# A change to a kernel

A Trainium2 kernel in raw Bass. Each change is traced through the code before it is run; then its result is given, and at the end why.

## The inputs

From the reference program:

~~~python
kernel_name = 'mk_decoder_postln_d4_seqx_r4_945b3a'
~~~

The reference program's inputs, by name, type and shape:

~~~text
x: float32 [16, 128, 256]
ctx_1024: float32 [16, 128, 256]
L0_attn_qkv_w: float32 [256, 768]
L0_attn_qkv_b: float32 [768]
L0_attn_out_w: float32 [256, 256]
L0_attn_out_b: float32 [256]
L0_attn_proj: float32 [16, 16, 64]
L0_xattn_Wq: float32 [256, 256]
L0_xattn_Wk: float32 [256, 256]
L0_xattn_Wv: float32 [256, 256]
L0_ffn_ln1_w: float32 [256]
L0_ffn_ln1_b: float32 [256]
L0_ffn_in_proj_w: float32 [768, 256]
L0_ffn_in_proj_b: float32 [768]
L0_ffn_out_proj_w: float32 [256, 256]
L0_ffn_out_proj_b: float32 [256]
L0_ffn_ln2_w: float32 [256]
L0_ffn_ln2_b: float32 [256]
L0_ffn_router_w: float32 [8, 256]
L0_ffn_w1: float32 [8, 256, 512]
L0_ffn_w2: float32 [8, 512, 256]
L1_attn_norm_w: float32 [256]
L1_attn_Wq: float32 [256, 256]
L1_attn_Wk: float32 [256, 128]
L1_attn_Wv: float32 [256, 128]
L1_attn_Wo: float32 [256, 256]
L1_attn_gate: float32 []
L1_attn_log_temperature: float32 []
L1_xattn_w: float32 [1, 1, 256]
L1_xattn_u: float32 [1, 1, 256]
L1_ffn_wr: float32 [256]
L1_ffn_br: float32 []
L1_ffn_W1: float32 [8, 256, 1024]
L1_ffn_b1: float32 [8, 1024]
L1_ffn_W2: float32 [8, 1024, 256]
L1_ffn_b2: float32 [8, 256]
L2_attn_qkv_w: float32 [256, 768]
L2_attn_c1: float32 []
L2_attn_c2: float32 []
L2_attn_conv1_w: float32 [4, 1, 3]
L2_attn_gn_g: float32 [4]
L2_attn_gn_b: float32 [4]
L2_attn_conv2_w: float32 [1, 4, 3]
L2_attn_conv2_b: float32 [1]
L2_attn_ch_w1: float32 [256, 64]
L2_attn_ch_b1: float32 [64]
L2_attn_ch_w2: float32 [64, 256]
L2_attn_ch_b2: float32 [256]
L2_attn_proj_w: float32 [256, 256]
L2_attn_proj_b: float32 [256]
L2_xattn_Wq: float32 [256, 256]
L2_xattn_bq: float32 [256]
L2_xattn_Wk: float32 [256, 256]
L2_xattn_bk: float32 [256]
L2_xattn_Wv: float32 [256, 256]
L2_xattn_bv: float32 [256]
L2_xattn_Wo: float32 [256, 256]
L2_xattn_bo: float32 [256]
L2_ffn_router_w: float32 [8, 256]
L2_ffn_router_bias: float32 [8]
L2_ffn_sw1: float32 [256, 512]
L2_ffn_sw3: float32 [256, 512]
L2_ffn_sw2: float32 [512, 256]
L2_ffn_ew1: float32 [8, 256, 256]
L2_ffn_ew2: float32 [8, 256, 256]
L3_attn_in_proj_w: float32 [1024, 256]
L3_attn_conv_w: float32 [512, 1, 4]
L3_attn_conv_b: float32 [512]
L3_attn_x_proj_w: float32 [544, 512]
L3_attn_dt_proj_w: float32 [512, 512]
L3_attn_dt_proj_b: float32 [512]
L3_attn_A_log: float32 [512, 16]
L3_attn_D: float32 [512]
L3_attn_out_proj_w: float32 [256, 512]
L3_ffn_k0: bool [512, 1024]
L3_ffn_k1: bool [1024, 1024]
L3_ffn_k2: bool [1024, 256]
L3_ffn_s0: float32 []
L3_ffn_s1: float32 []
L3_ffn_s2: float32 []
~~~

## The kernel

This version passes the check below. Parts that the changes do not touch are left out, as marked.

~~~python
from contextlib import ExitStack
import concourse.bass as bass
from concourse import mybir
F32 = mybir.dt.float32
BF16 = mybir.dt.bfloat16
F32R = mybir.dt.float32r
I32 = mybir.dt.int32
U8 = mybir.dt.uint8
ALU = mybir.AluOpType
ACT = mybir.ActivationFunctionType
AX_X = mybir.AxisListType.X
P = 128
NB = 4
# ... lines 14 to 68 left out
        self.before = sb("earlier_expert", [P, EXPERTS * EXPERTS])
# ... lines 70 to 107 left out
def tiles(ap, k):
    return ap.rearrange("p (k n) -> p k n", k=k)
def seq(b):
    return slice(b * P, (b + 1) * P)
# ... lines 112 to 191 left out
class Norms:
# ... lines 193 to 198 left out
    def root(self, chain, g):
        nc, of = self.net.nc, slice(NB * g, NB * (g + 1))
# ... lines 201 to 407 left out
def of_group(g):
    return slice(NB * g, NB * (g + 1))
# ... lines 410 to 427 left out
    kind, of = (("x", g - 2), ("c", g - 1), ("y", g - 1), ("", -1))[b]
# ... lines 429 to 550 left out
def l0_attn(net, prefetch):
    nc = net.nc
    w = net.weights("l0_attn")
    wqk, wv, wo = tiles(w["wqk"], FT), tiles(w["wv"], FT), tiles(w["wo"], FT)
    proj = tiles(w["proj"], 8)
# ... lines 556 to 558 left out
    def pair_cols(i):
        return slice((i % 2) * W, (i % 2 + 1) * W)
# ... lines 561 to 564 left out
        of = (("x", (k - 8) // 2), ("y", (k - 4) // 2)) if k % 2 == 0 else (("v", k // 2 + 1), ("c", (k - 3) // 2))
# ... lines 566 to 569 left out
    with ExitStack() as sub:
# ... lines 571 to 577 left out
        slots_sb = [tiles(net.r[:, 2 * i:2 * i + 2, :].rearrange("p b d -> p (b d)"), 4) for i in range(2)]
# ... lines 579 to 589 left out
        with nc.Block() as block:
# ... lines 591 to 600 left out
            def _(pe):
# ... lines 602 to 644 left out
                def score(k):
                    src, at = prime[k // 2 % 2], seq(k % 2)
                    for u in range(2):
                        for i in range(4):
                            for j in range(2):
                                of = slice(64 * j, 64 * j + 64)
# ... lines 651 to 815 left out
def l0_xattn(net, prefetch):
    nc = net.nc
    w = net.weights("l0_xattn")
    wq, wk, wv = (tiles(w[n], FT) for n in ("wq", "wk", "wv"))
# ... lines 820 to 904 left out
def l0_ffn_attention(net, prefetch):
    nc = net.nc
    w = net.weights("l0_ffn_attention")
    wq, wk, wv, wo = (tiles(w[n], FT) for n in ("wq", "wk", "wv", "wo"))
    with ExitStack() as sub:
# ... lines 910 to 912 left out
        router = tiles(net.weights("l0_ffn_experts")["router"], FT)
        net.weights("l0_ffn_attention")
        route = net.routing
# ... lines 916 to 929 left out
        before, after = Norms(net, sb, "h", h_root), Norms(net, sb, "x", rstd_ready)
        cT = tiles(net.r[:].rearrange("p b d -> p (b d)"), FT)
        normed = net.normed_all
        last = NB * (GROUPS - 1)
        with nc.Block() as block:
# ... lines 935 to 940 left out
            def _(pe):
# ... lines 942 to 946 left out
                def work(out, kind, g, i):
                    xT = net.xT_all[:, g, :, :]
                    if kind in "hx":
                        pe.wait_ge(h_ready if kind == "h" else x_ready, NB * (g + 1))
                        return turn(out, normed[:, NB * g:NB * (g + 1), :], g, i)
# ... lines 952 to 968 left out
                    if kind == "count":
                        return route.count_pe(pe, out, of_group(g))
# ... lines 971 to 997 left out
            def _(dve):
                chain = Chain(dve, dve_steps)
                def take(src, kind, g, i):
# ... lines 1001 to 1005 left out
                    if kind == "y":
                        x1 = normed[:, NB * g + 2 * i:NB * g + 2 * i + 2, :]
# ... lines 1008 to 1015 left out
                    if kind == "count":
                        return route.take_dve(src, of_group(g))
# ... lines 1018 to 1020 left out
                def shift(g):
                    heads.wait_taken(dve, heads.number["keys", g, 0])
                    chain(nc.vector.reduce_max(mx[:, of_group(g)], prob[:], AX_X))
                    nc.vector.tensor_tensor(prob[:], prob[:], mx[:, of_group(g)].unsqueeze(2).broadcast_to(
                        [P, NB, EXPERTS]), ALU.subtract).then_inc(shifted_ready, 1)
                def choose(g):
                    of, tt = of_group(g), nc.vector.tensor_tensor
                    dve.wait_ge(weighed, g + 1)
                    chain(nc.vector.reduce_sum(total[:, of], prob[:], AX_X))
                    chain(nc.vector.reciprocal(total[:, of], total[:, of]))
                    chain(tt(prob[:], prob[:], total[:, of].unsqueeze(2).broadcast_to([P, NB, EXPERTS]), ALU.mult))
                    ranks_dve(net, chain, prob[:], greater[:], equal[:])
                def mark(g):
                    of, tt = of_group(g), nc.vector.tensor_tensor
                    mark_dve(net, chain, chosen[:], greater[:], equal[:], ranks[:])
                    chain(tt(route.gates[:, of, :], prob[:], chosen[:], ALU.mult))
                    chain(nc.vector.tensor_copy(route.mask[:, of, :], chosen[:]))
                    route.sofar_dve(chain, of)
                def place(g):
                    heads.wait_taken(dve, heads.number["count", g, 0])
                    route.slots_dve(chain, of_group(g))
                    if g == GROUPS - 1:
                        route.table_dve(chain)
                        nc.vector.engine_nop().then_inc(table_ready, 1)
                def first_norm(g):
                    dve.wait_ge(net.x_back[0][g], 16 * NB)
                    for n in range(NB * g, NB * (g + 1)):
                        before.take(chain, n, net.x_all[:, n, :])
                    before.root(chain, g)
                def rest(k):
                    g, b = divmod(k, NB)
                    if b == 0 and g + 2 < GROUPS:
                        first_norm(g + 2)
                    for of in routed_in(k, "shift"):
                        shift(of)
                    if b == 2 and 1 <= g <= GROUPS:
                        dve.wait_ge(heads.taken_dve, heads.dve_upto[heads.number["y", g - 1, 1]])
                        nc.vector.engine_nop().then_inc(x1_ready, 1)
                        for n in range(NB * (g - 1), NB * g):
                            after.take(chain, n, normed[:, n, :])
                        after.root(chain, g - 1)
                    if b == 2 and g == GROUPS:
                        dve.wait_ge(base_ready, GROUPS)
                        dve.wait_ge(x_ready, last)
                        for n in range(last, SEQUENCES):
                            after.normalise(nc.vector, dve.wait_ge, n, normed[:, n, :], normed[:, n, :], x_ready)
                    for kind, do in (("place", place), ("choose", choose), ("mark", mark),
                                     ("weigh", lambda of: route.weights_dve(chain, of_group(of)))):
                        for of in routed_in(k, kind):
                            do(of)
                route.clear_dve(chain)
                dve.wait_ge(net.ready["l0_ffn_attention"], 16)
                for g in range(2):
                    first_norm(g)
                    for n in range(NB * g, NB * (g + 1)):
                        before.normalise(nc.vector, dve.wait_ge, n, normed[:, n, :], net.x_all[:, n, :], h_ready)
                heads.run_dve(dve, chain, take, rest)
            @block.gpsimd
            def _(pool):
                tt = nc.gpsimd.tensor_tensor
                def with_bias(g):
                    heads.wait_taken(pool, heads.number["h", g, 1])
                    pool.wait_ge(net.x_back[0][g], 16 * NB)
                    of = slice(NB * g, NB * (g + 1))
                    tt(normed[:, of, :], net.x_all[:, of, :], w["bo"].unsqueeze(1).broadcast_to([P, NB, D]),
                       ALU.add).then_inc(xb_ready, 1)
                def base(g):
                    pool.wait_ge(x1_ready, g + 1)
                    of = slice(NB * g, NB * (g + 1))
                    tt(net.x_all[:, of, :], net.x_all[:, of, :], normed[:, of, :], ALU.add).then_inc(base_ready, 1)
                heads.run_pool()
                pool.wait_ge(net.ready["l0_ffn_attention"], 16)
                with_bias(0)
                with_bias(1)
                for n in range(2 * NB, 3 * NB):
                    before.normalise(nc.gpsimd, pool.wait_ge, n, normed[:, n, :], net.x_all[:, n, :], h_ready)
                with_bias(2)
                for n in range(last, SEQUENCES):
                    before.normalise(nc.gpsimd, pool.wait_ge, n, normed[:, n, :], net.x_all[:, n, :], h_ready)
                for g in range(2, GROUPS):
                    base(g - 2)
                    pool.wait_ge(base_ready, g - 1)
                    for n in range(NB * (g - 2), NB * (g - 1)):
                        after.normalise(nc.gpsimd, pool.wait_ge, n, normed[:, n, :], normed[:, n, :], x_ready)
                    if g == 2:
                        with_bias(GROUPS - 1)
                route.scatter_pool(pool, normed, of_group(0))
                base(GROUPS - 2)
# ... lines 1109 to 1116 stand in the diff
    net.end_sublayer()
def ranks_dve(net, chain, key, greater, equal):
    nc, n = net.nc, key.shape[1]
    shape = [P, n, EXPERTS, EXPERTS]
    other = key.unsqueeze(2).broadcast_to(shape)
    own = key.unsqueeze(3).broadcast_to(shape)
    chain.step(nc.vector.tensor_tensor(greater, other, own, ALU.is_gt))
    chain(nc.vector.tensor_tensor(equal, other, own, ALU.is_equal))
    chain(nc.vector.tensor_tensor(equal.rearrange("p b e o -> p b (e o)"),
                                  equal.rearrange("p b e o -> p b (e o)"),
                                  net.before[:].unsqueeze(1).broadcast_to([P, n, EXPERTS * EXPERTS]),
                                  ALU.mult))
def mark_dve(net, chain, chosen, greater, equal, rank):
    nc = net.nc
    chain(nc.vector.tensor_tensor(greater, greater, equal, ALU.add))
    chain(nc.vector.reduce_sum(rank, greater, AX_X))
    chain(nc.vector.tensor_scalar(chosen, rank, 2.0, None, ALU.is_lt))
def floor_dve(nc, chain, out, src, whole, above):
    chain(nc.vector.tensor_copy(whole, src))
    chain(nc.vector.tensor_tensor(above, whole, src, ALU.is_gt))
    chain(nc.vector.tensor_tensor(out, whole, above, ALU.subtract))
class Routing:
    def __init__(self, net, sb, name, top_k):
        self.net, self.top_k, self.cols = net, top_k, EXPERT_COLS[name]
        self.tiles, self.tile = TILE_COUNTS[name], TILE_ROWS[name]
        wide = [P, SEQUENCES, EXPERTS]
        self.mask = sb("chosen_mask", wide, BF16)
        self.sofar = sb("chosen_so_far", [P, GROUPS + 1, EXPERTS], BF16)
        self.of_round = sb("chosen_in_round", [P, EXPERTS])
        self.rank, self.gates, self.picked = (sb(n, wide) for n in ("slots", "gates", "picked"))
        self.slot = [sb(f"slot{k}", [P, SEQUENCES]) for k in range(top_k)]
        self.slot_no = [sb(f"slot_number{k}", [P, SEQUENCES], I32) for k in range(top_k)]
        self.weight = [sb(f"slot_gate{k}", [P, SEQUENCES]) for k in range(top_k)]
        self.counts, self.need, self.upto, self.part = (sb(n, [P, EXPERTS]) for n in (
            "counts", "tiles_needed", "tiles_up_to", "part"))
        self.whole = sb("whole_tiles", [P, EXPERTS], I32)
        table_room = net.ctx_room[1][:].rearrange("p b d -> p (b d)")[:, NB * D - 320:].bitcast(BF16)
        self.past = [table_room[:, i * 320:i * 320 + self.tiles * EXPERTS].rearrange("p (t e) -> p t e", t=self.tiles)
                     for i in range(2)]
        self.expert, self.first, self.row = (sb(n, [P, self.tiles]) for n in ("tile_expert", "tile_first", "tile_row"))
        self.table = sb("tile_table", [P, 2, self.tiles], I32)
        self.scattered = net.scattered
        self.rows_moved = net.rows_moved
        net.rows_moved += top_k
    def begin(self, signals):
        self.mask_ready, self.slots_ready = signals
        self.rounds = {}
    def round(self, of):
        return self.rounds.setdefault((of.start, of.stop), len(self.rounds) + 1)
    def clear_dve(self, chain):
        chain(self.net.nc.vector.memset(self.sofar[:, 0, :], 0.0))
    def sofar_dve(self, chain, of):
        nc, r = self.net.nc, self.round(of)
        nc.vector.engine_nop().then_inc(self.mask_ready, 1)
        if of.stop < SEQUENCES:
            chain(nc.vector.reduce_sum(self.of_round[:], self.mask[:, of, :].rearrange("p b e -> p e b"), AX_X))
            chain(nc.vector.tensor_tensor(self.sofar[:, r, :], self.sofar[:, r - 1, :], self.of_round[:], ALU.add))
    def count_pe(self, pe, bank, of):
        pe.wait_ge(self.mask_ready, self.round(of))
        m, ones, r = of.stop - of.start, self.net.ones[:], self.round(of)
        end = m + (of.stop == SEQUENCES)
        def from_tile(ap, first):
            return (bank[:, first * EXPERTS:end * EXPERTS].rearrange("p (b e) -> p b e", e=EXPERTS),
                    ap.unsqueeze(1).broadcast_to([P, end - first, EXPERTS]))
        out, before = from_tile(self.sofar[:, r - 1, :], 0)
        pe.matmul(out, ones, before, start=True, stop=False)
        for n in range(end - 1):
            out, chosen = from_tile(self.mask[:, of.start + n, :], n + 1)
            pe.matmul(out, ones, chosen, start=False, stop=False)
        return pe.matmul(bank[:, 0:m * EXPERTS], self.net.earlier[:],
                         self.mask[:, of, :].rearrange("p b e -> p (b e)"), start=False, stop=True)
    def take_dve(self, bank, of):
        nc, m = self.net.nc, of.stop - of.start
        ins = nc.vector.tensor_tensor(self.rank[:, of, :],
                                      bank[:, 0:m * EXPERTS].rearrange("p (b e) -> p b e", b=m),
                                      self.net.slot0[:].unsqueeze(1).broadcast_to([P, m, EXPERTS]), ALU.add)
        if of.stop == SEQUENCES:
            ins = nc.vector.tensor_copy(self.counts[:], bank[:, m * EXPERTS:(m + 1) * EXPERTS])
        return ins
    def slots_dve(self, chain, of):
        nc, m = self.net.nc, of.stop - of.start
        tt = nc.vector.tensor_tensor
        rank, mask, gates = self.rank[:, of, :], self.mask[:, of, :], self.gates[:, of, :]
        chain(tt(rank, rank, mask, ALU.mult))
        if self.top_k == 1:
            chain(nc.vector.reduce_sum(self.slot[0][:, of], rank, AX_X))
            nc.vector.tensor_copy(self.slot_no[0][:, of], self.slot[0][:, of]).then_inc(self.slots_ready, 1)
            return
        low, high = (self.slot[k][:, of] for k in range(2))
        chain(nc.vector.reduce_max(high, rank, AX_X))
        chain(nc.vector.tensor_copy(self.slot_no[1][:, of], high))
        chain(nc.vector.reduce_sum(low, rank, AX_X))
        chain(tt(low, low, high, ALU.subtract))
        nc.vector.tensor_copy(self.slot_no[0][:, of], low).then_inc(self.slots_ready, 1)
    def weights_dve(self, chain, of):
        nc, m = self.net.nc, of.stop - of.start
        tt = nc.vector.tensor_tensor
        rank, mask, gates, picked = (a[:, of, :] for a in (self.rank, self.mask, self.gates, self.picked))
        for k in range(2):
            chain(tt(picked, rank, self.slot[k][:, of].unsqueeze(2).broadcast_to([P, m, EXPERTS]), ALU.is_equal))
            chain(tt(picked, picked, mask, ALU.mult))
            chain(tt(picked, picked, gates, ALU.mult))
            chain(nc.vector.reduce_sum(self.weight[k][:, of], picked, AX_X))
    def table_dve(self, chain):
        net, nc = self.net, self.net.nc
        tt, ts = nc.vector.tensor_tensor, nc.vector.tensor_scalar
        need, upto, part = self.need[:], self.upto[:], self.part[:]
        chain(ts(upto, self.counts[:], 1.0 / self.tile, (self.tile - 1.0) / self.tile, ALU.mult, ALU.add))
        floor_dve(nc, chain, need, upto, self.whole[:], part)
        chain(nc.vector.tensor_copy(upto, need))
        for k in (1, 2, 4):
            chain(nc.vector.tensor_copy(part, upto))
            chain(tt(upto[:, k:], part[:, k:], part[:, 0:EXPERTS - k], ALU.add))
        shape = [P, self.tiles, EXPERTS]
        number = net.tile_no[:, 0:self.tiles]
        chain(tt(self.past[0], number.unsqueeze(2).broadcast_to(shape), upto.unsqueeze(1).broadcast_to(shape),
                 ALU.is_ge))
        chain(nc.vector.reduce_sum(self.expert[:], self.past[0], AX_X))
        chain(tt(self.past[1], self.past[0], need.unsqueeze(1).broadcast_to(shape), ALU.mult))
        chain(nc.vector.reduce_sum(self.first[:], self.past[1], AX_X))
        chain(tt(self.first[:], number, self.first[:], ALU.subtract))
        chain(ts(self.first[:], self.first[:], float(self.tile), None, ALU.mult))
        chain(ts(self.row[:], self.expert[:], float(ROWS), None, ALU.mult))
        chain(tt(self.row[:], self.row[:], self.first[:], ALU.add))
        chain(nc.vector.tensor_copy(self.table[:, 0, :], self.row[:]))
        chain(ts(self.expert[:], self.expert[:], EXPERTS - 1.0, float(self.cols), ALU.min, ALU.mult))
        chain(nc.vector.tensor_copy(self.table[:, 1, :], self.expert[:]))
    def scatter_pool(self, pool, source, of):
        net, nc = self.net, self.net.nc
        if self.round(of) == 1:
            pool.wait_ge(net.slots_zeroed, 16 * (EXPERTS + 1))
        pool.wait_ge(self.slots_ready, self.round(of))
        for n in range(of.start, of.stop):
            for k in range(self.top_k):
                nc.gpsimd.indirect_dma_start(
                    net.slots_dram, bass.IndirectOffsetOnAxis(ap=self.slot_no[k][:, n:n + 1], axis=0),
                    source[:, n, :], None).then_inc(self.scattered, 16)
def first_weights(net, name):
    room = net.xT_all[:].rearrange("p g f t -> p (g f t)")
    if name == "l0_ffn_experts":
        return [(room[:, 2048 * t:2048 * (t + 1)], None) for t in range(2)], 32
    if name == "l1_ffn":
        return [(room[:, 0:4096], net.ctx_room[0][:].rearrange("p b d -> p (b d)")[:, 0:8 + D])], 64
    return [], 0
def load_first_weights(sp, net, name):
    params, table, cols = net.params[name + "_experts"], net.routing.table, EXPERT_COLS[name]
    for t, (both, biases) in enumerate(first_weights(net, name)[0]):
        n = both.shape[1]
        at = sp.value_load(table[0:1, 1, t:t + 1], min_val=0, max_val=(EXPERTS - 1) * cols)
        sp.dma_start(both, params[:, bass.ds(at, n)]).then_inc(net.first_weights, 16)
        if biases is not None:
            sp.dma_start(biases, params[:, n:][:, bass.ds(at, cols - n)]).then_inc(net.first_weights, 16)
class Sparse:
    XT, HIDDEN, OUT = (0, 1), (2, 3, 4, 7), (5, 6)
    def __init__(self, net, sub, name, signals, routing, n_hidden, func, rooms, scale=None, bias=False):
        top_k = routing.top_k
        self.net, self.name, self.top_k, self.n, self.func = net, name, top_k, n_hidden, func
        self.rooms, self.x_rooms, self.scale, self.bias = rooms, min(rooms, 4) if TILE_ROWS[name] > P else rooms, scale, bias
        self.tiles, self.tile = TILE_COUNTS[name], TILE_ROWS[name]
        self.first, self.first_ready = first_weights(net, name)
        self.blocks, self.per_bank = self.tile // P, min(512 // self.tile, n_hidden)
        (self.xT_in_psum, self.xT_ready, self.hidden_in_psum, self.hidden_ready, self.out_in_psum,
         self.out_ready) = signals[4:10]
        self.y_rooms = 2 if self.blocks > 1 else 4
        at = 10 + self.y_rooms
        self.stored, self.x_loaded = signals[10:at], signals[at:at + self.x_rooms]
        self.w_loaded = signals[at + self.x_rooms:at + self.x_rooms + rooms]
        assert len(self.w_loaded) == rooms
        self.scattered, self.gathered = net.scattered, net.gathered
        self.rows_moved = routing.rows_moved
        self.cols = EXPERT_COLS[name]
        self.slot_no, self.weight, self.table = routing.slot_no, routing.weight, routing.table
        sb = net.scratch(sub)
        self.xt = [sb(f"tile_x{i}", [P, self.blocks, D]) for i in range(self.x_rooms)]
        room = sb("tile_weights", [P, rooms * self.cols])
        self.w = [room[:, i * self.cols:(i + 1) * self.cols] for i in range(rooms)]
        self.xT = [sb(f"tile_xT{i}", [P, FT, self.tile]) for i in range(2)]
        self.hidden = [sb(f"hidden{i}", [P, n_hidden, self.tile]) for i in range(2)]
        self.y = [net.r[:, i:i + 1, :] if self.blocks == 1 else sb(f"tile_y{i}", [P, self.blocks, D])
                  for i in range(self.y_rooms)]
    def weights_of(self, t):
        if t < len(self.first):
            return self.first[t]
        room, both = self.w[self.room_of(t)], 2 * self.n * D
        return room[:, 0:both], room[:, both:]
    def room_of(self, t):
        return (t - len(self.first)) % self.rooms
    def w1(self, t):
        return tiles(self.weights_of(t)[0][:, 0:self.n * D], FT)
    def w2(self, t):
        return tiles(self.weights_of(t)[0][:, self.n * D:2 * self.n * D], self.n)
    def b1(self, t, m):
        return self.weights_of(t)[1][:, m:m + 1]
    def b2(self, t):
        return self.weights_of(t)[1][:, self.n:self.n + D]
    def tile_rows(self, row):
        return self.net.slots_dram[bass.ds(row, self.tile), :].rearrange("(j p) d -> p j d", p=P)
    def run_sp(self, sp, at_tile={}):
        net = self.net
        row = {}
        def load_x(t):
            if t >= self.x_rooms:
                sp.wait_ge(self.xT_in_psum, t - self.x_rooms + 1)
            row[t] = sp.value_load(self.table[0:1, 0, t:t + 1], min_val=0,
                                   max_val=EXPERTS * ROWS + (self.tiles - 1) * self.tile)
            sp.dma_start(self.xt[t % self.x_rooms][:], self.tile_rows(row[t])).then_inc(
                self.x_loaded[t % self.x_rooms], 16)
        def load_w(t):
            if t < len(self.first):
                return
            if t >= len(self.first) + self.rooms:
                sp.wait_ge(self.out_in_psum, t - self.rooms + 1)
                if self.bias:
                    sp.wait_ge(self.out_ready, t - self.rooms + 1)
            at = sp.value_load(self.table[0:1, 1, t:t + 1], min_val=0, max_val=(EXPERTS - 1) * self.cols)
            sp.dma_start(self.w[self.room_of(t)],
# ... lines 1333 to 1341 left out
        for t in range(self.tiles):
            if t + early < self.tiles:
# ... lines 1344 to 1350 left out
    def wait_stored(self, engine):
        for i in range(self.y_rooms):
            engine.wait_ge(self.stored[i], 16 * ((self.tiles - 1 - i) // self.y_rooms + 1))
    def run_pe(self, pe):
# ... lines 1355 to 1391 left out
        for t in range(self.tiles):
            if t + 1 < self.tiles:
                hidden(t + 1)
            if t + 2 < self.tiles:
                turn(t + 2)
            out(t)
    def run_act(self, act):
        net, units, per = self.net, self.n // self.per_bank, self.per_bank
        for t in range(self.tiles):
# ... lines 1401 to 1414 left out
    def run_dve(self, dve):
# ... lines 1416 to 1429 left out
        for t in range(self.tiles):
            if t + 2 < self.tiles:
# ... lines 1432 to 1517 left out
        homes, route = Homes(net), net.routing
# ... lines 1519 to 1545 left out
class Turns:
    LN2, LN1, NEW, RMS = slice(0, 4), slice(4, 8), slice(8, 12), slice(12, 16)
# ... lines 1548 to 1561 left out
        of = ((self.LN2, i - 2), (self.LN1, i - 1), (self.NEW, i + 2), (self.RMS, i + 2))
# ... lines 1563 to 1565 left out
    def roots(self, chain, i):
# ... lines 1567 to 1575 left out
        of = slice(measured[0].start, measured[-1].stop)
        chain(ts(self.var[:, r, of], var[:, of], EPS, None, ALU.add))
        new, rms, every = self.NEW, self.RMS, slice(members[0].start, members[-1].stop)
# ... lines 1579 to 1593 left out
def l1_attn(net, prefetch):
    nc = net.nc
    w = net.weights("l1_attn")
    wq, wkv, wo = (tiles(w[n], FT) for n in ("wq", "wkv", "wo"))
    with ExitStack() as sub:
# ... lines 1599 to 1622 left out
        route = net.routing
# ... lines 1624 to 1626 left out
        ROUNDS, COUNT = [of_group(g) for g in range(GROUPS)], 7
# ... lines 1628 to 1633 left out
        with nc.Block() as block:
# ... lines 1635 to 1645 left out
            def _(pe):
# ... lines 1647 to 1676 left out
                def four(u, lhs_tile, rhs_tile, mask, done, shift):
# ... lines 1678 to 1688 left out
                    for a in range(4):
                        b, i = 2 * u + a // 2, a % 2
                        for j in range(2):
                            rows = slice(HD * j, HD * (j + 1))
# ... lines 1693 to 1858 left out
            def _(dve):
# ... lines 1860 to 1917 left out
                def second(g):
                    dve.wait_ge(gate_ready, g + 1)
                    dve.wait_ge(wkv_in_psum, g + 1)
                    for i in range(2):
                        of = slice(2 * i, 2 * i + 2)
# ... lines 1923 to 1994 left out
            def _(pool):
# ... lines 1996 to 2001 left out
                for of in ROUNDS:
                    pool.wait_ge(x2_ready, of.stop)
                    route.scatter_pool(pool, net.x_all, of)
# ... lines 2005 to 2026 left out
def l2_attn(net, prefetch):
    nc = net.nc
    w = net.weights("l2_attn")
    wqk, wv, wo, ch_w1 = (tiles(w[n], FT) for n in ("wqk", "wv", "wo", "ch_w1"))
    c1, c2, conv2_b = w["c1"], w["c2"], w["conv2_b"]
    ROWS = slice(0, CT_)
    with ExitStack() as sub:
# ... lines 2034 to 2065 left out
        with nc.Block() as block:
# ... lines 2067 to 2153 left out
            def _(act):
                def arrive(g):
                    of = slice(NB * g, NB * (g + 1))
# ... lines 2157 to 2216 left out
            def _(dve):
                chain = Chain(dve, dve_steps)
                tt, ts, stt = nc.vector.tensor_tensor, nc.vector.tensor_scalar, nc.vector.scalar_tensor_tensor
                def arrive(g):
                    of = slice(NB * g, NB * (g + 1))
# ... lines 2222 to 2338 left out
def l2_xattn(net, prefetch):
    nc = net.nc
    router = tiles(net.weights("l2_ffn")["router"], FT)
    w = net.weights("l2_xattn")
    wq, wk, wv, wo = (tiles(w[n], FT) for n in ("wq", "wk", "wv", "wo"))
    with ExitStack() as sub:
# ... lines 2345 to 2352 left out
        cT = tiles(net.r[:].rearrange("p b d -> p (b d)"), FT)
# ... lines 2354 to 2448 left out
def l2_ffn(net, prefetch):
    nc = net.nc
    w = net.weights("l2_ffn")
    router, sw1, sw3, sw2 = tiles(w["router"], FT), tiles(w["sw1"], FT), tiles(w["sw3"], FT), tiles(w["sw2"], 4)
    with ExitStack() as sub:
# ... lines 2454 to 2457 left out
        route = Routing(net, sb, "l2_ffn", 2)
# ... lines 2459 to 2461 left out
        gates, every = route.gates, slice(0, SEQUENCES)
# ... lines 2463 to 2466 left out
        base = tiles(net.xT_all[:].rearrange("p g f t -> p (g f t)"), SEQUENCES)
# ... lines 2468 to 2475 left out
        with nc.Block() as block:
# ... lines 2477 to 2593 left out
            def _(pool):
                route.scatter_pool(pool, net.x_all, every)
# ... lines 2596 to 2622 left out
class StepWeights:
    BANKS = (2, 3, 6, 7)
    def __init__(self, net, signals):
# ... lines 2626 to 2631 left out
        self.rank, self.dt = tiles(w["w_rank"], DT_), tiles(w["w_dt"], DT_)
# ... lines 2633 to 2655 left out
def l3_attn(net, prefetch):
    nc = net.nc
    w = net.weights("l3_attn")
    w_in, w_bc, w_out = tiles(w["w_in"], FT), tiles(w["w_bc"], DT_), tiles(w["w_out"], DT_)
    w_step = tiles(w["w_rank"], DT_)
    taps = w["w_dt"].rearrange("p (m k n) -> p m k n", m=DT_, k=TAPS)
    total = GROUPS * UNITS
    with ExitStack() as sub:
# ... lines 2664 to 2679 left out
        x_in = tiles(spare[:, 0:DT_ * T], DT_)
# ... lines 2681 to 2689 left out
        base = tiles(net.xT_all[:].rearrange("p g f t -> p (g f t)"), SEQUENCES)
# ... lines 2691 to 2711 left out
        with nc.Block() as block:
# ... lines 2713 to 3001 left out
            def _(dve):
# ... lines 3003 to 3051 left out
                def first_steps():
                    of = slice(0, 2)
# ... lines 3054 to 3180 left out
def l3_xattn(net, prefetch):
    nc = net.nc
    net.stage = "l3_xattn"
    with ExitStack() as sub:
# ... lines 3185 to 3193 left out
        with nc.Block() as block:
# ... lines 3195 to 3241 left out
            def _(act):
# ... lines 3243 to 3248 left out
                def root(g):
                    of = slice(NB * g, NB * (g + 1))
# ... lines 3251 to 3267 left out
            def _(dve):
# ... lines 3269 to 3272 left out
                for g in range(GROUPS):
                    of = slice(NB * g, NB * (g + 1))
# ... lines 3275 to 3306 left out
def l3_ffn(net, prefetch):
    nc = net.nc
    w = net.weights("l3_ffn")
    with ExitStack() as sub:
# ... lines 3311 to 3320 left out
        k0, k1, k2 = tiles(bits[:, 0:4096], 4), tiles(bits[:, 4096:4096 + 8192], 8), tiles(bits[:, 4096 + 8192:BITS], 8)
# ... lines 3322 to 3478 left out
def decoder(nc, x, ctx, out, params, cols, consts):
    with ExitStack() as cx:
# ... lines 3481 to 3634 left out
        with ExitStack() as early:
# ... lines 3636 to 3644 left out
            with ExitStack() as first:
                net.normed_all = first.enter_context(nc.sbuf_tensor("normed", [P, SEQUENCES, D], F32))
# ... lines 3647 to 3798 left out
        "before": np.tile(np.tril(np.ones((EXPERTS, EXPERTS), np.float32), -1).reshape(1, -1), (P, 1)),
# ... lines 3800 to 3809 left out
~~~

## The check

Each version is built for the chip and then run in the instruction-level simulator with its race detector on. The run must end, and the outputs must be finite and agree with the reference within bounds. A version can fail by a data race, a semaphore race, a deadlock, NaN or inf, wrong values, a read of memory that it has not written, or a refusal by the build. The simulator fills memory that was never written with NaN and refuses most reads of bytes that still belong to an earlier tile. The race detector takes semaphore waits and drains, with what follows from them, as order. Queue order serves between TensorE's matmuls and transposes, except in the row-tile case below; on another engine it does not order a compute instruction's write after an earlier compute instruction's read, whatever the distance. It also counts as data races, when nothing orders them, two engines on one PSUM bank and 32-partition quadrant, reads included; two matmuls from different row tiles of one tiling mode into one bank and quadrant; and two Pool instructions in which different Q7 cores both read or both write the same 16 partitions, the cores being counted from each operand's start partition. A wait on an engine's compute instruction covers its earlier compute instructions. Most reads of SBUF or PSUM bytes last written under another tensor's name are refused, padding included.

## Change 1, to the kernel above

~~~diff
--- before.py
+++ after.py
@@ -1109,8 +1109,9 @@
                 pool.wait_ge(base_ready, GROUPS - 1)
                 for n in range(NB * (GROUPS - 2), last):
                     after.normalise(nc.gpsimd, pool.wait_ge, n, normed[:, n, :], normed[:, n, :], x_ready)
-                route.scatter_pool(pool, normed, of_group(1))
+                route.scatter_pool(pool, normed, slice(NB, NB + 1))
                 base(GROUPS - 1)
+                route.scatter_pool(pool, normed, slice(NB + 1, 2 * NB))
                 pool.wait_ge(x_ready, SEQUENCES)
                 for g in range(2, GROUPS):
                     route.scatter_pool(pool, normed, of_group(g))
~~~

### Trace

1. The single hunk, in order. Pool's `route.scatter_pool(pool, normed, of_group(1))` becomes `route.scatter_pool(pool, normed, slice(NB, NB + 1))`, which covers row 4. `base(GROUPS - 1)` stays. A new `route.scatter_pool(pool, normed, slice(NB + 1, 2 * NB))` covers rows 5 to 7. Touched: reads of `normed` and `slot_no`, indirect writes to `net.slots_dram`, increments of `scattered`, the wait on `slots_ready`, and the dictionary `rounds`.

2. Group count. The code handles n in 0..7 on DVE (`for g in range(2)`), then on Pool `range(2 * NB, 3 * NB)` and `range(last, SEQUENCES)` with `last = NB * (GROUPS - 1)`. Biases run `with_bias(0)`, (1), (2) and `with_bias(GROUPS - 1)`. This fits GROUPS = 4 and SEQUENCES = 16, with `of_group` giving (0,4), (4,8), (8,12), (12,16).

3. Coverage of rows. Old: rows 4..7, `top_k` DMAs each. New: row 4, then 5, 6, 7. The same number of DMAs and the same `then_inc(self.scattered, 16)` total result. No row is lost or doubled, so later counts on `scattered` would match if all of them were issued.

4. Does the second piece come too late for anything it reads? `base(3)` writes `net.x_all[:, 12:16, :]` and reads `normed` rows 12..15. The scatter source is `normed` rows 5..7, normalised in an earlier loop. The two areas are disjoint, so the move itself creates no data conflict with `base(3)`.

5. What does the scatter wait on? `pool.wait_ge(self.slots_ready, self.round(of))`. The target is not derived from row numbers but from `self.rounds.setdefault((of.start, of.stop), len(self.rounds) + 1)`. An unseen pair of bounds gets a fresh number, one past the current dictionary length. (4,5) and (5,8) are pairs that no other printed call uses.

6. Registration by the time Pool's body is traced. The printed order of block bodies is pe, then dve, then gpsimd. PE calls `route.count_pe(pe, out, of_group(g))`, whose first line calls `self.round(of)`; DVE calls `route.sofar_dve(chain, of)` per group through `mark`. So (0,4), (4,8), (8,12), (12,16) hold 1, 2, 3, 4 before the Pool body. Then `scatter_pool(..., of_group(0))` looks up 1 and waits for slots_ready >= 1. The call with (4,5) creates 5. The call with (5,8) creates 6. The later of_group(2) and of_group(3) look up 3 and 4.

7. How high does `slots_ready` go? Only `slots_dve` increments it: either branch of `top_k` ends in exactly one `.then_inc(self.slots_ready, 1)`. It is called by `place(g)` as `route.slots_dve(chain, of_group(g))`, once per group. First trip 1, middle trip 2 or 3, last trip 4. No printed line adds a fifth increment, and the passing code's own targets 1 to 4 agree with that count.

8. Does the guard for round 1 change? `if self.round(of) == 1` is met only by of_group(0), already called earlier in Pool. The `slots_zeroed` wait stays in place.

9. Could the body order be otherwise, with Pool registered first? Then (0,4)=1, (4,5)=2, (5,8)=3, (8,12)=4, (12,16)=5, and of_group(3) would wait for 5 against a top of 4. That order would fail too, so the forecast of a failure does not depend on it.

10. Following the stall. Pool stops at `wait_ge(slots_ready, 5)` ahead of `base(GROUPS - 1)`. So `base_ready` stays at 3. DVE at `b == 2 and g == GROUPS` runs `dve.wait_ge(base_ready, GROUPS)`, needing 4, and stops too. Even if DVE finished every `place`, the value would end at 4, so Pool is never released. The later scatters behind that wait are never issued.

11. Weighing. The rows, source and counts of the split are sound, and steps 3 and 4 give no race. The wait of step 6 exceeds everything step 7 can deliver, on every schedule, and is met at the first piece before any altered DMA starts. The operands are of the kinds already used, so a build refusal has no printed ground. The forecast is a hang with Pool waiting for 5 on `slots_ready`.

Verdict before the run: it deadlocks (chance of passing: 3 in 100).

### Result

The version deadlocked.

~~~text
DeadlockException: Deadlock detected!
simulate(): machine quiescent with 15 timeline(s) still parked — deadlock:
  Core 0: ACT is stuck at I-5895 (Activation, kernel.py:990): signal10 (Sem110) is 63 and must be >= 64. PL I-22082 (TensorTensor, kernel.py:3091) would add 1, but comes 415 instructions after I-6790, where PL is stuck; 153 more instructions would add to it.
  Core 0: DVE is stuck at I-6528 (EventSemaphore, just before kernel.py:210): signal18 (Sem118) is 3 and must be >= 4. PL I-6796 (TensorTensor, kernel.py:1090) would add 1, but comes 4 instructions after I-6790, where PL is stuck; 294 more instructions would add to it.
  Core 0: PL is stuck at I-6790 (RegisterMove, just before kernel.py:1252): signal25 (Sem125) is 2 and must be >= 5. SP I-7086 (DMACopy, kernel.py:1333) would add 16, but comes 86 instructions after I-4074, where SP is stuck; 47 more instructions
~~~

## Trying a fix

Step 6 found this fault. PL's line shows signal25, evidently `slots_ready`, at 2 and needing 5, the number minted for `(4,5)`; PL's line is cut afterwards. Each piece must keep its own rows but wait for group 1's round, hence a separate row argument.

~~~diff
--- before.py
+++ after.py
@@ -1110,7 +1110,7 @@
                 for n in range(NB * (GROUPS - 2), last):
                     after.normalise(nc.gpsimd, pool.wait_ge, n, normed[:, n, :], normed[:, n, :], x_ready)
-                route.scatter_pool(pool, normed, slice(NB, NB + 1))
+                route.scatter_pool(pool, normed, of_group(1), slice(NB, NB + 1))
                 base(GROUPS - 1)
-                route.scatter_pool(pool, normed, slice(NB + 1, 2 * NB))
+                route.scatter_pool(pool, normed, of_group(1), slice(NB + 1, 2 * NB))
                 pool.wait_ge(x_ready, SEQUENCES)
                 for g in range(2, GROUPS):
@@ -1243,10 +1243,11 @@
         chain(ts(self.expert[:], self.expert[:], EXPERTS - 1.0, float(self.cols), ALU.min, ALU.mult))
         chain(nc.vector.tensor_copy(self.table[:, 1, :], self.expert[:]))
-    def scatter_pool(self, pool, source, of):
+    def scatter_pool(self, pool, source, of, rows=None):
         net, nc = self.net, self.net.nc
         if self.round(of) == 1:
             pool.wait_ge(net.slots_zeroed, 16 * (EXPERTS + 1))
         pool.wait_ge(self.slots_ready, self.round(of))
-        for n in range(of.start, of.stop):
+        rows = rows or of
+        for n in range(rows.start, rows.stop):
             for k in range(self.top_k):
                 nc.gpsimd.indirect_dma_start(
~~~

Both pieces now look up `(4,8)` and wait for 2, which the message shows was reached. Pool can then issue row 4, run `base(GROUPS - 1)` and release DVE. The second wait for 2 may see 3 or 4, but those increments follow the second on DVE. The DMA total is unchanged. A left-out consumer that relies on the old order of scatters and `base` remains a small risk. Chance of passing: 93 in 100.

The patched version passed the check.

The run confirms that both pieces get past their waits and that the kernel ends with right values; it was not run on a chip. The patch cures the fault and gives up nothing: row 4 still goes before `base(GROUPS - 1)` and rows 5 to 7 after it. The second piece's wait for 2 repeats one that Pool has already passed. Reading signal25 as `slots_ready` rests on the target of 5, since its creation is left out. No other printed call needs the same mending.

## Why change 1 failed

The rule comes from the code: in `self.rounds.setdefault((of.start, of.stop), len(self.rounds) + 1)` the bounds are the name of a round, so a wait may use only bounds for which DVE runs `slots_dve`. Before the change `of_group(1)` gave Pool the same bounds as PE and DVE. A chip would hang too: the Trainium skill's page on debugging hangs lists an unsatisfiable semaphore wait as a usual cause of a hang (not run).

The trace in hindsight. The forecast was right, by the true cause. Step 6 decided it, with step 7's count of at most four increments. Step 10's halves match the message: Pool parked at the unreachable target and DVE parked one short on `base_ready`. Its "Even if DVE finished every `place`" is only a bound; the run stopped at 2. The 5 in the message also settles step 9's doubt: with Pool's body traced first, (4,5) would have been 2, so the four groups were registered before it. Step 2 inferred GROUPS = 4, and the waits for 4 and 5 agree. The patched version supports steps 3 and 4, that splitting the rows around `base(GROUPS - 1)` is itself harmless.

To carry over. When a change alters the bounds of a slice passed to a helper, check whether the helper also uses that slice as a key for a semaphore target, and compare the new target with the number of increments the producers issue.
